# A change to a kernel

A Trainium2 kernel in raw Bass. Each change is traced through the code before it is run; then its result is given, and at the end why.

## The inputs

From the reference program:

~~~python
kernel_name = 'mk_seq_postln_d1_jaxref_r4_d4c86f'
_drawn_inputs = setup_inputs
def setup_inputs(seed: int=0):
    np.random.seed(seed)
    _w = jnp.asarray
    def _L0_attn_setup():
        import jax, jax.numpy as jnp
        import numpy as np
        B, T, D = (2, 512, 1024)
        H = 32
        HKV = 1
        HD = D // H
        key = jax.random.key(seed)
        ks = jax.random.split(key, 9)
        s = lambda fan_in: 1.0 / np.sqrt(fan_in)
        return {'x': jax.random.normal(ks[0], (B, T, D), dtype=jnp.float32), 'wq_w': jax.random.normal(ks[1], (H * HD, D), dtype=jnp.float32) * s(D), 'wq_b': jax.random.normal(ks[2], (H * HD,), dtype=jnp.float32) * 0.02, 'wk_w': jax.random.normal(ks[3], (HKV * HD, D), dtype=jnp.float32) * s(D), 'wk_b': jax.random.normal(ks[4], (HKV * HD,), dtype=jnp.float32) * 0.02, 'wv_w': jax.random.normal(ks[5], (HKV * HD, D), dtype=jnp.float32) * s(D), 'wv_b': jax.random.normal(ks[6], (HKV * HD,), dtype=jnp.float32) * 0.02, 'wo_w': jax.random.normal(ks[7], (D, H * HD), dtype=jnp.float32) * s(H * HD), 'wo_b': jax.random.normal(ks[8], (D,), dtype=jnp.float32) * 0.02}
    _L0_attn_in = _L0_attn_setup()
    def _L0_ffn_setup():
        import jax, jax.numpy as jnp
        import numpy as np
        FP8_MAX = 448.0
        EPS = 1e-12
        key = jax.random.key(seed)
        kx, kw = jax.random.split(key)
        x = jax.random.normal(kx, (8, 512, 1024), dtype=jnp.float32)
        weight = jax.random.normal(kw, (1024, 1024), dtype=jnp.float32) * 0.02
        return {'x': x, 'weight': weight}
    _L0_ffn_in = _L0_ffn_setup()
    _d = {'L0_attn_x': _L0_attn_in['x'], 'L0_attn_wq_w': _L0_attn_in['wq_w'], 'L0_attn_wq_b': _L0_attn_in['wq_b'], 'L0_attn_wk_w': _L0_attn_in['wk_w'], 'L0_attn_wk_b': _L0_attn_in['wk_b'], 'L0_attn_wv_w': _L0_attn_in['wv_w'], 'L0_attn_wv_b': _L0_attn_in['wv_b'], 'L0_attn_wo_w': _L0_attn_in['wo_w'], 'L0_attn_wo_b': _L0_attn_in['wo_b'], 'L0_ffn_weight': _L0_ffn_in['weight']}
    _x0 = _d['L0_attn_x']
    _d['L0_attn_x'] = jax.random.normal(jax.random.fold_in(jax.random.key(seed), 1), (2, 2048, 1024), dtype=_x0.dtype)
    del _x0
    return _d
def setup_inputs(seed=0):
    import zlib
    import numpy as np
    out = dict(_drawn_inputs(seed))
    spreads = {}
    factors = {'L0_attn_wq_b': 31.818, 'L0_attn_wk_b': 64.0, 'L0_attn_wo_b': 3.015}
    for name, (base, spread) in spreads.items():
        noise = np.random.default_rng([zlib.crc32(name.encode()), seed]).standard_normal(out[name].shape)
        drawn = base * np.exp(spread * noise) if base else spread * noise
        out[name] = jnp.asarray(drawn.astype(out[name].dtype))
    for name, factor in factors.items():
        out[name] = (out[name] * factor).astype(out[name].dtype)
    return out
~~~

## The kernel

This version passes the check below. Parts that the changes do not touch are left out, as marked.

~~~python
from contextlib import ExitStack
import concourse.bass as bass
from concourse import mybir
F32 = mybir.dt.float32
F32R = mybir.dt.float32r
BF16 = mybir.dt.bfloat16
I32 = mybir.dt.int32
ALU = mybir.AluOpType
ACT = mybir.ActivationFunctionType
AX = mybir.AxisListType
RMAX = bass.bass_isa.ReduceOp.max
P = 128
FP8_MAX = 448.0
# ... lines 14 to 17 left out
def build(nc, x_t, x, w_qkv, b_qkv, w_o, b_o, w_f, out, B, T, H):
    D = x.shape[1]
    HD = D // H
    KT = D // P
    NB = 512
    TB = B * T // NB
    JB = T // NB
    QT = NB // P
    TT = T // P
    TILES = B * TT
    HG = P // HD
    G = H // HG
    MT = G + 1
    NH = D // 512
    SR = 3 * HD
    SM = SR + 2
    SCALE = float(HD) ** -0.5
    SAFE_NORMS = (EXP_SAFE / SCALE) ** 2
    SLOTS = QT
    REPS = HD // HG
    FIXED = 4 + HG
    LN = 7
    LN2 = 6
    assert KT == B * G // 2
# ... lines 42 to 49 stand in the diff
    x_tiles = x.rearrange("(n p) d -> n p d", p=P)
    out_tiles = out.rearrange("(n p) d -> n p d", p=P)
    ctx = ExitStack()
    def sem(name):
        return ctx.enter_context(nc.semaphore(name))
    with ctx:
# ... lines 56 to 68 stand in the diff
            xt_raw = sb("xt_raw", [P, KT, NB], F32, s)
            xt_hi = sb("xt_hi", [P, 2, KT, NB], F32R, s)
            xt_lo0 = sb("xt_lo0", [P, KT, NB], F32R, s)
            with ExitStack() as s_stage:
                w_stage = sb("w_stage", [P, 2, KT, P], F32, s_stage)
# ... lines 74 to 91 stand in the diff
        with ExitStack() as s:
            wo_hi = sb("wo_hi", [P, KT, D], F32R, s)
# ... lines 94 to 110 stand in the diff
                end_res = sb("end_res", [P, QT, D], F32, s_end)
# ... lines 112 to 125 stand in the diff
            wf_lo = sb("wf_lo", [P, KT, D], F32R, s)
            s.enter_context(nc.sbuf_tensor("res_place", [P, D], F32))
            wf = sb("wf", [P, KT, D], F32, s)
            x1 = sb("x1", [P, 4, D], F32, s)
            x_sim = sb("x_sim", [P, 2, D], F32, s)
            xs_hi = sb("xs_hi", [P, 2, KT, P], F32R, s)
            xs_lo = sb("xs_lo", [P, 2, KT, P], F32R, s)
            y2 = sb("y2", [P, 2, D], F32, s)
            stats2 = sb("stats2", [P, 2, NH, 6], F32, s)
            moments2 = sb("moments2", [P, 2, 4], F32, s)
        bank = ctx.enter_context(nc.psum_tensor("bank", [P, 8, 512], F32))
        Y_BANK, DEN_BANK, KV_BANK = 7, 6, 6
# ... lines 138 to 147 left out
        qkv_done = sem("qkv_done")
        raw_ready = sem("raw_ready")
        sq_ready = sem("sq_ready")
        norm_done = sem("norm_done")
        norm_read = sem("norm_read")
        hi_cut = sem("hi_cut")
        lo_cut = sem("lo_cut")
# ... lines 155 to 161 stand in the diff
        k_sq = sem("k_sq")
# ... lines 163 to 174 stand in the diff
        m_turned = sem("m_turned")
        m_hi_cut, m_lo_cut = sem("m_hi_cut"), sem("m_lo_cut")
        m_sent = sem("m_sent")
        attend_go = sem("attend_go")
        wo_in = [sem(f"wo_in{i}") for i in range(4)]
# ... lines 180 to 186 stand in the diff
        masked = sem("masked")
        pv_done = sem("pv_done")
        acc_done = sem("acc_done")
        den_done = sem("den_done")
        den_read = sem("den_read")
        spread_done = sem("spread_done")
# ... lines 193 to 199 left out
        end_in = [sem(f"end_in{t}") for t in range(QT)]
        res_ready = sem("res_ready")
        ln1 = sem("ln1")
        x1_sent = sem("x1_sent")
        end_sent = sem("end_sent")
        piece_in = sem("piece_in")
        piece_clip = sem("piece_clip")
        piece_sent = sem("piece_sent")
# ... lines 208 to 215 left out
        t_lo = sem("t_lo")
        f_done = sem("f_done")
# ... lines 218 to 221 left out
        SEQ_GROUPS = JB * G
        def key_tiles(j):
            return QT * (j + 1)
        def group(b, j, gp, r):
            return b * SEQ_GROUPS + (j * G + r) + gp * 2
# ... lines 227 to 229 left out
        def projected(b, j, gp):
            return b * TT + (j - 1) * QT + gp
        def stored_alone(b, j, gp):
            return b * (TT - QT) + (j - 1) * QT + gp
        def first_query(j, t):
            return P * max(0, t - QT * j)
        def pairs_of_groups(eng, b, body):
            for j in range(JB):
                first, last = int(j == 0), int(j == JB - 1)
# ... lines 239 to 250 left out
        def wait_apart(eng, semaphore, value):
            eng.wait_ge(semaphore, value)
            eng.sem_inc(passed, 1)
        def one(ap):
            return ap.rearrange("p a n -> p (a n)")
# ... lines 256 to 259 left out
        def _(sp):
# ... lines 261 to 266 left out
            for half in range(2):
                k = slice(half * KT // 2, (half + 1) * KT // 2)
                sp.dma_start(xt_raw[:, k], x_t[0, :, k]).then_inc(xt_in, 16)
                sp.wait_ge(xt_in, 16 * (half + 1))
            for m in range(1, MT):
                load_w(m)
            sp.dma_start(wf_tile[:], w_f[:, 0]).then_inc(wf_tile_in, 16)
            with sp.Fori(1, TB) as tb:
                for half in range(2):
                    k = slice(half * KT // 2, (half + 1) * KT // 2)
                    sp.wait_ge(xt_cut, tb * 2 + (half + 1))
                    sp.dma_start(xt_raw[:, k], x_t[bass.ds(tb, 1), :, k].rearrange("a p k n -> p (a k) n")).then_inc(xt_in, 16)
                    wait_apart(sp, xt_in, tb * 32 + 16 * (half + 1))
                sp.wait_ge(wf_tile_read, tb + 1)
                sp.dma_start(wf_tile[:], one(w_f[:, bass.ds(tb, 1)])).then_inc(wf_tile_in, 16)
# ... lines 282 to 290 stand in the diff
            sp.sem_inc(project_over, 1)
            needed = sp.value_load(flag[0:1, 0:1], min_val=0, max_val=1)
# ... lines 293 to 302 stand in the diff
                            head = bass.ds(hp * 2 + r, 1)
                            sp.wait_ge(m_turned, n + 1)
                            for rows, src in ((0, q_hi_m), (HD, q_lo_m), (2 * HD, q_hi_m)):
                                sp.dma_start(q_m[rows:rows + HD, r].bitcast(F32).rearrange("p (t n) -> p t n", n=NB),
# ... lines 307 to 345 stand in the diff
                pairs_of_groups(sp, b, body)
                for t in range(QT):
                    tile = projected(b, JB, t)
                    if t == 0:
# ... lines 350 to 356 stand in the diff
            sp.wait_ge(x1_sent, 16 * (TILES - B * QT + 1))
            for r in range(4):
                sp.dma_start(x1[:, r], x1_d[r]).then_inc(x1_in[r], 16)
            sp.wait_ge(end_sent, 16 * QT * (B + 1))
            with sp.Fori(1, TILES // 4) as i:
                for r in range(4):
                    sp.wait_ge(f_read, i * 4 + r + 1)
                    sp.dma_start(x1[:, r], x1_d[bass.ds(i * 4 + r, 1)].rearrange("a p d -> p (a d)")).then_inc(x1_in[r], 16)
# ... lines 365 to 367 left out
        def _(pool):
            pool.sem_inc(xt_cut, 2)
            nc.gpsimd.memset(ident[:], 0.0).then_inc(consts, 1)
            nc.gpsimd.memset(mask_bf[:], 0.0).then_inc(consts, 1)
# ... lines 372 to 375 left out
            nc.gpsimd.affine_select(out=ident[:], in_=ident[:], compare_op=ALU.not_equal, fill=1.0,
                                    base=0, pattern=[[-1, P]], channel_multiplier=1).then_inc(consts, 1)
            nc.gpsimd.affine_select(out=mask_bf[:], in_=mask_bf[:], compare_op=ALU.is_ge, fill=MASKED,
                                    base=0, pattern=[[-1, P]], channel_multiplier=1).then_inc(consts, 1)
            for h in range(HG):
                pool.wait_ge(consts, 7 + h)
# ... lines 382 to 387 stand in the diff
                wait_apart(pool, done, before + (NH + 2))
                nc.gpsimd.tensor_tensor(moments[:, 2:3], moments[:, 1:2], exponent[:], ALU.pow).then_inc(done, 1)
            def cut_x(i, r):
                tb = i * 2 + r
                wait_apart(pool, qkv_done, tb * MT + MT)
                if r == 1:
                    pool.wait_ge(w_cut, MT)
                for half in range(2):
                    k = slice(half * KT // 2, (half + 1) * KT // 2)
# ... lines 397 to 400 left out
                    nc.gpsimd.tensor_tensor(xt_lo[r][:, k], xt_raw[:, k], xt_hi[:, r, k].bitcast(F32), ALU.subtract).then_inc(xt_cut, 1)
            cut_x(0, 1)
            with pool.Fori(1, TB // 2) as i:
                for r in range(2):
                    cut_x(i, r)
# ... lines 406 to 428 stand in the diff
                    if j > 0:
                        tile = projected(b, j, gp)
                        wait_apart(pool, att_hi_cut, tile + 1)
                        heads = att[:, (j - 1) % 2 * G:(j - 1) % 2 * G + G, bass.ds(gp * P, P)]
                        nc.gpsimd.tensor_tensor(att_lo[:], heads, att_hi[:].bitcast(F32), ALU.subtract).then_inc(att_cut, 1)
                    for r in range(2):
                        n, s0 = group(b, j, gp, r), step(b, j, gp, r)
                        for i in range(QT):
                            t = QT * j + i
                            off = first_query(j, t)
                            wait_apart(pool, p_done, s0 * 2 + (2 * t + 4))
                            tri = prob[:, t % SLOTS, :, off:off + P]
                            nc.gpsimd.affine_select(out=tri, in_=tri, compare_op=ALU.is_ge, fill=0.0, base=0,
                                                    pattern=[[0, HG], [1, P]], channel_multiplier=-1).then_inc(masked, 1)
                        if j > 0 and r == 0:
                            pool.wait_ge(res_in, stored_alone(b, j, gp) * 16 + 16)
                            nc.gpsimd.tensor_tensor(res[:], res[:], bo[:], ALU.add).then_inc(res_ready, 1)
# ... lines 446 to 448 left out
                for t in range(QT):
                    tile = projected(b, JB, t)
                    pool.wait_ge(att_hi_cut, tile + 1)
                    heads = att[:, (JB - 1) % 2 * G:(JB - 1) % 2 * G + G, t * P:(t + 1) * P]
# ... lines 453 to 480 left out
        def _(act):
# ... lines 482 to 499 left out
            def send(tb, m):
                act.wait_ge(lo_cut, tb * G + (m + 3))
                rows = slice(m * P, (m + 1) * P)
                act.dma_start(q_hi_d[bass.ds(tb, 1), rows].rearrange("a p n -> p (a n)"), part_hi[:, m % 2].bitcast(F32)).then_inc(part_sent[m % 2], 16)
                act.dma_start(q_lo_d[bass.ds(tb, 1), rows].rearrange("a p n -> p (a n)"), part_lo[:, m % 2].bitcast(F32)).then_inc(part_sent[m % 2], 16)
            def add_bias(tb, m, at):
                act.wait_ge(qkv_done, tb * MT + (at + 1 + 2 * MT))
                if m == G:
                    nc.scalar.activation(one(kv[:, bass.ds(tb, 1)]), bank[:, KV_BANK], ACT.Identity, bias=bias[:, m:m + 1]).then_inc(raw_ready, 1)
                else:
                    u = tb * G + m
                    act.wait_ge(lo_cut, u + 1)
                    nc.scalar.activation(raw[:, m % 2], bank[:, m % 2], ACT.Identity, bias=bias[:, m:m + 1]).then_inc(raw_ready, 1)
                    act.wait_ge(norm_done, u + 1)
                    nc.scalar.activation(sq[:, m % 2], bank[:, m % 2], ACT.Square, bias=bias[:, m:m + 1]).then_inc(sq_ready, 1)
            with act.Fori(0, TB - 1) as tb:
                for m in range(MT):
                    add_bias(tb, m, m)
                    if m >= 1:
                        send(tb, m - 1)
            def square_keys(tb):
                act.wait_ge(centred, tb // JB + 1)
# ... lines 522 to 532 stand in the diff
                if m >= 1:
                    send(TB - 1, m - 1)
# ... lines 535 to 547 stand in the diff
            act.wait_ge(qkv_done, (TB + 2) * MT)
            act.dma_start(bo[:], b_o).then_inc(bo_in, 16)
            for k in range(4):
                upper_wo(k)
            for k in range(4, KT):
                act.wait_ge(wo_cut, k - 3)
# ... lines 554 to 558 left out
            with act.If(needed == 1):
                act.sem_inc(m_sent, 32 * JB)
                with act.Fori(0, B) as b:
                    with act.Fori(0, H) as h:
                        act.wait_ge(m_lo_cut, b * H + h + 2)
                        for c, part in ((0, max_hi), (1, max_lo)):
                            for j in range(JB):
                                act.dma_start(max_d[c].rearrange("t h (q p) -> (t h) q p", p=P)[bass.ds(b * (JB * H) + j * H + h, 1)].rearrange("a q p -> (a q) p"),
                                              part[j * QT:(j + 1) * QT].bitcast(F32)).then_inc(m_sent, 16)
            with act.Fori(0, B) as b:
                act.wait_ge(end_sent, b * (16 * QT) + 16 * QT)
                act.wait_ge(ln1, b * (TT * LN) + LN)
                def body(j, gp, first, last):
                    for r in range(2):
                        s0 = step(b, j, gp, r)
                        for t in range(key_tiles(j)):
                            off = first_query(j, t)
                            act.wait_ge(pv_done, s0 + (t + 1))
                            act.wait_ge(acc_done, s0 + (t + 1))
                            for p in range(2):
                                act.wait_ge(s_done, s0 * 2 + (2 * t + p + 2))
                                nc.scalar.activation(prob[:, t % SLOTS, 2 * p:2 * p + 2, off:NB], bank[:, 2 * p:2 * p + 2, off:NB],
                                                     ACT.Exp, scale=SCALE).then_inc(p_done, 1)
                            if t == 1 and not (first and r == 0):
                                act.wait_ge(pv_done, s0 + SLOTS)
                                nc.scalar.activation(group_before(j, gp, r), bank[:, 4 + (1 - r)], ACT.Copy).then_inc(pv_moved, 1)
                            if j > 0 and r == 0 and t == key_tiles(j) // 2 - 1:
# ... lines 586 to 591 stand in the diff
                nc.scalar.activation(att[:, (JB - 1) % 2 * G + G - 1], bank[:, 5], ACT.Copy).then_inc(pv_moved, 1)
                def end_store(t):
                    tile = projected(b, JB, t)
                    act.wait_ge(ln1, tile * LN + (LN + 6))
                    act.dma_start(x1_d[bass.ds(tile, 1)].rearrange("a p d -> p (a d)"), end_res[:, t]).then_inc(end_sent, 16)
                for t in range(QT):
                    act.wait_ge(att_ready, b * SEQ_GROUPS + (SEQ_GROUPS + 2))
                    act.wait_ge(y_done, projected(b, JB, t) * 2 + 2)
                    heads = att[:, (JB - 1) % 2 * G:(JB - 1) % 2 * G + G, t * P:(t + 1) * P]
                    nc.scalar.activation(end_hi[:, t % 2], heads, ACT.Copy).then_inc(att_hi_cut, 1)
                    if t >= 2:
                        end_store(t - 2)
                end_store(QT - 2)
                end_store(QT - 1)
# ... lines 606 to 609 left out
            def upper(r, n):
                act.wait_ge(t_done, n + 3)
                act.wait_ge(f_done, n + 1)
                nc.scalar.activation(xs_hi[:, r % 2].rearrange("p k n -> p (k n)"),
                                     bank[:, 2 * (r % 2):2 * (r % 2) + 2].rearrange("p k n -> p (k n)"), ACT.Copy).then_inc(t_hi, 1)
# ... lines 615 to 628 left out
        def _(dve):
# ... lines 630 to 661 left out
            def cut_queries(tb, m, at):
# ... lines 663 to 667 left out
                nc.vector.tensor_tensor(part_lo[:, m % 2], raw[:, m % 2], part_hi[:, m % 2].bitcast(F32), ALU.subtract).then_inc(lo_cut, 1)
                if m >= 1:
                    norm(tb, m - 1)
                if m == 1:
                    dve.wait_ge(wf_tile_in, tb * 16 + 16)
                    nc.vector.tensor_reduce(amax_w[:, bass.ds(tb, 1)], wf_tile[:], AX.X, ALU.max, apply_absolute_value=True).then_inc(wf_tile_read, 1)
            def sum_keys(tb, at):
                dve.wait_ge(raw_ready, tb * MT + (at + 3))
                nc.vector.reduce_sum(centre_part[0:SR, bass.ds(tb, 1)], one(kv[0:SR, bass.ds(tb, 1)]), AX.X).then_inc(k_summed, 1)
            with dve.Fori(0, TB - 1) as tb:
# ... lines 678 to 681 left out
            def centre_keys(b):
                keys = kv[0:SR, b * JB:(b + 1) * JB]
                dve.wait_ge(k_summed, TB + 2 * b)
                nc.vector.reduce_sum(centre[0:SR, b:b + 1], centre_part[0:SR, b * JB:(b + 1) * JB], AX.X).then_inc(k_summed, 1)
                dve.wait_ge(k_summed, TB + 2 * b + 1)
                nc.vector.tensor_scalar(centre[0:SR, b:b + 1], centre[0:SR, b:b + 1], 1.0 / T, None, ALU.mult).then_inc(k_summed, 1)
                dve.wait_ge(k_summed, TB + 2 * b + 2)
# ... lines 689 to 696 stand in the diff
            sum_keys(TB - 1, 0)
            for m in range(G):
                cut_queries(TB - 1, m, m + 1)
                if m < 2:
                    centre_keys(m)
                if m == 2:
                    dve.wait_ge(v_turned, 1)
                    nc.vector.tensor_copy(v_t[:].rearrange("p t q d -> p (t q d)"), bank[:, 4:6].rearrange("p a n -> p (a n)")).then_inc(v_copied, 1)
# ... lines 705 to 712 left out
            nc.vector.memset(small[:, 0:3], 0.0).then_inc(bound_steps, 1)
            dve.wait_ge(bound_steps, 1)
            nc.vector.tensor_reduce(small[:, 0:1], norms[:, :, 0:G], AX.XY, ALU.max).then_inc(bound_steps, 1)
            nc.vector.tensor_reduce(small[0:HD, 1:2], one(norms[0:HD, :, G:MT]), AX.X, ALU.max).then_inc(bound_steps, 1)
            nc.vector.tensor_reduce(small[:, 2:3], amax_w[:], AX.X, ALU.max).then_inc(bound_steps, 1)
# ... lines 718 to 763 left out
            with dve.Fori(0, B) as b:
                def body(j, gp, first, last):
                    for r in range(2):
                        n, s0 = group(b, j, gp, r), step(b, j, gp, r)
                        NT = key_tiles(j)
                        dve.wait_ge(den_done, n + 1)
                        for t in range(NT):
                            off = first_query(j, t)
                            if t >= 1:
                                dve.wait_ge(p_done, s0 * 2 + (2 * t + 4))
                                if t >= QT * j:
                                    dve.wait_ge(masked, n * QT + (t - QT * j + 1))
                                new = prob[:, t % SLOTS, :, off:NB]
                                if t == 1:
                                    if off > 0:
                                        nc.vector.tensor_copy(acc[:, r, :, 0:off], prob[:, 0, :, 0:off])
                                    nc.vector.tensor_tensor(acc[:, r, :, off:NB], prob[:, 0, :, off:NB], new, ALU.add).then_inc(acc_done, 2)
                                else:
                                    dve.wait_ge(acc_done, s0 + (t + SLOTS))
                                    nc.vector.tensor_tensor(acc[:, r, :, off:NB], acc[:, r, :, off:NB], new, ALU.add).then_inc(acc_done, 1)
                            if t == 2 and not (first and r == 0):
                                invert(n - 1)
                            if t == 3 and not (first and r == 0):
                                normalise_group(n - 1, group_before(j, gp, r))
# ... lines 788 to 796 stand in the diff
                                    add_residual(res[:], tile, 0, Y_BANK)
                                if r == 1 and t == min(NT // 2 + 4, NT - 1):
                                    add_residual(res[:], tile, 1, Y_BANK)
                                    dve.wait_ge(y_read, tile * 2 + 4)
                                    moments_of(res[:], stats[:, 0], moments[:, 0], ln1, tile * LN + LN)
                                if r == 1 and t == NT - 1:
                                    normalise(res[:], moments[:, 0], ln1, tile * LN + LN)
                                    largest(res[:], tile)
                pairs_of_groups(dve, b, body)
                invert(b * SEQ_GROUPS + (SEQ_GROUPS - 1))
                normalise_group(b * SEQ_GROUPS + (SEQ_GROUPS - 1), att[:, (JB - 1) % 2 * G + G - 1])
                def end_normalise(t):
                    tile = projected(b, JB, t)
                    normalise(end_res[:, t], moments[:, t % 2], ln1, tile * LN + LN)
# ... lines 811 to 871 left out
        def _(pe):
# ... lines 873 to 886 left out
            def project(tb, r, m):
# ... lines 888 to 892 left out
                dst = bank[:, m % 2 if m < G else KV_BANK]
                for k in range(KT):
                    if k % (KT // 2) == 0:
                        pe.wait_ge(xt_cut, tb * 2 + (2 + k // (KT // 2) + 1))
                    for a, c in THREE:
                        last = nc.tensor.matmul(dst, (w_hi, w_lo)[a][:, m, k], (xt_hi[:, r], xt_lo[r])[c][:, k],
# ... lines 899 to 909 left out
            def turn_values():
                pe.wait_ge(raw_ready, (TB - 1) * MT + 3)
                for tt in range(TILES):
                    tb, q = tt // QT, tt % QT
                    last = nc.tensor.transpose(bank[:, 4 + tt // (TILES // 2), tt % (TILES // 2) * HD:(tt % (TILES // 2) + 1) * HD],
                                               kv[SR:P, tb, q * P:(q + 1) * P], ident[SR:P, SR:P])
                last.then_inc(v_turned, 1)
            def key_norm(tb):
# ... lines 918 to 920 left out
                nc.tensor.matmul(bank[:, 6 + tb % 2], head_sum[0:HD, :], k_square[0:HD, tb % 2], start=True, stop=True).then_inc(k_norm_done, 1)
# ... lines 922 to 931 left out
            norm(TB - 1, G - 1)
            pe.wait_ge(flag_ready, 1)
            needed = pe.value_load(flag[0:1, 0:1], min_val=0, max_val=1)
# ... lines 935 to 941 stand in the diff
                            pe.wait_ge(m_q_in[r], b * (48 * H // 2) + hp * 48 + 48)
                            for q in range(TT):
                                pe.wait_ge(m_s_read, n * TT + (q + 1))
                                if q == 0:
                                    pe.wait_ge(m_lo_cut, n + 1)
                                queries = q_m[:, r, q * P:(q + 1) * P]
                                for c in range(q // 4 + 1):
# ... lines 949 to 961 stand in the diff
                for i in range(len(todo) * part // parts, len(todo) * (part + 1) // parts):
                    k, a, c = todo[i]
                    last = nc.tensor.matmul(bank[:, y_bank], (hi, lo)[a][:, k], (wo_hi, wo_lo)[c][:, k, cols],
# ... lines 965 to 977 stand in the diff
                    for h in range(HG):
                        for c in range(QT):
                            last = nc.tensor.matmul(bank[c * HD:(c + 1) * HD, DEN_BANK, 0:P], head_col[:, h], acc[:, r, h, c * P:(c + 1) * P],
                                                    start=(h == 0), stop=(h == HG - 1), skip_group_check=True)
                    last.then_inc(den_done, 1)
                def spread_out(n):
                    pe.wait_ge(den_read, n + 1)
# ... lines 985 to 991 stand in the diff
                    NT = key_tiles(j)
                    for r in range(2):
                        n, s0 = group(b, j, gp, r), step(b, j, gp, r)
                        for t in range(NT):
                            if t + 1 < NT:
                                scores(s0, j, r, t + 1)
                            elif not (last_pair and r == 1):
                                pe.wait_ge(q_in, n * 64 + 128)
                                scores(s0 + NT, 0, 1 - r, 0)
                            off = first_query(j, t)
                            if t == 0:
                                pe.wait_ge(pv_moved, n + 1)
                            pe.wait_ge(p_done, s0 * 2 + (2 * t + 4))
# ... lines 1005 to 1011 stand in the diff
                                pe.wait_ge(acc_done, s0 + SLOTS)
                                denominators(n - 1, 1 - r)
                            if t == 3 and not (first and r == 0):
                                spread_out(n - 1)
                            if j > 0 and t in (window := projection_steps(j, r)):
                                if t == window[0]:
                                    tile = projected(b, j, gp)
                                    pe.wait_ge(wo_cut, KT)
                                    pe.wait_ge(att_cut, tile + 1)
                                    pe.wait_ge(y_read, tile * 2 + (r + 2))
                                half_projection(att_hi, att_lo, r, Y_BANK, t - window[0], len(window))
                pairs_of_groups(pe, b, body)
                pe.wait_ge(acc_done, (b + 1) * SEQ_STEPS + SLOTS)
                denominators(b * SEQ_GROUPS + (SEQ_GROUPS - 1), 1)
                spread_out(b * SEQ_GROUPS + (SEQ_GROUPS - 1))
                for t in range(QT):
                    tile = projected(b, JB, t)
                    pe.wait_ge(att_cut, tile + 1)
                    for half in range(2):
                        if t == 0 and half == 0:
                            pe.wait_ge(y_read, tile * 2 + 2)
                            pe.wait_ge(att_ready, b * SEQ_GROUPS + (SEQ_GROUPS + 2))
# ... lines 1034 to 1036 left out
            def turn(r, n):
                pe.wait_ge(sim_ready, n * 2 + 2)
                pe.wait_ge(t_lo, n + 1)
                for k in range(KT):
                    last = nc.tensor.transpose(bank[:, 2 * (r % 2) + k // 4, (k % 4) * P:(k % 4 + 1) * P], x_sim[:, r % 2, k * P:(k + 1) * P], ident[:])
                last.then_inc(t_done, 1)
            def product(r, n):
                pe.wait_ge(t_lo, n + 3)
                pe.wait_ge(f_read, n + 3)
                for h in range(NH):
                    cols = slice(h * 512, (h + 1) * 512)
                    for k in range(KT):
                        pe.wait_ge(wf_cut, k + 1)
                        for a, c in THREE:
                            last = nc.tensor.matmul(bank[:, 4 + 2 * (r % 2) + h], (xs_hi, xs_lo)[a][:, r % 2, k], (wf_hi, wf_lo)[c][:, k, cols],
# ... lines 1052 to 1066 left out
def kernel(L0_attn_x, L0_attn_wq_w, L0_attn_wq_b, L0_attn_wk_w, L0_attn_wk_b, L0_attn_wv_w, L0_attn_wv_b,
# ... lines 1068 to 1072 left out
    B, T, D = x.shape
# ... lines 1074 to 1077 left out
    blocks = flat.reshape(-1, 512, kt, P).transpose(0, 3, 2, 1)
# ... lines 1079 to 1095 left out
~~~

## The check

Each version is built for the chip and then run in the instruction-level simulator with its race detector on. The run must end, and the outputs must be finite and agree with the reference within bounds. A version can fail by a data race, a semaphore race, a deadlock, NaN or inf, wrong values, a read of memory that it has not written, or a refusal by the build. The simulator fills memory that was never written with NaN and refuses most reads of bytes that still belong to an earlier tile.

## Change 1, to the kernel above

~~~diff
--- before.py
+++ after.py
@@ -42,8 +42,6 @@
     assert HG == 4 and NH == 2 and TB == KT and G == 2 * QT and JB % 2 == 0 and TILES % 4 == 0
     q_hi_d = nc.dram_tensor("q_hi_d", (TB, H * HD, NB), F32).ap()
     q_lo_d = nc.dram_tensor("q_lo_d", (TB, H * HD, NB), F32).ap()
-    k_st_d = nc.dram_tensor("k_st_d", (TB, SR, NB), F32).ap()
-    v_d = nc.dram_tensor("v_d", (TB, P, QT, HD), F32).ap()
     max_d = nc.dram_tensor("max_d", (2, TB, H, NB), F32).ap()
     wf_sim_d = nc.dram_tensor("wf_sim_d", (P, KT, D), F32).ap()
     x1_d = nc.dram_tensor("x1_d", (TILES, P, D), F32).ap()
@@ -56,13 +54,16 @@
         def sb(name, shape, dt=F32, stack=ctx):
             return stack.enter_context(nc.sbuf_tensor(name, shape, dt))
         ident = sb("ident", [P, P])
-        ident_bf = sb("ident_bf", [P, P], BF16)
-        mask_bf = sb("mask_bf", [P, P], BF16)
         amax_x = sb("amax_x", [P, TILES])
         amax_w = sb("amax_w", [P, KT])
         small = sb("small", [P, 32])
         exponent = sb("exponent", [P, 1])
         flag = sb("flag", [P, 1], I32)
+        v_t = sb("v_t", [P, TB, QT, HD])
+        head_col = sb("head_col", [P, HG, HD])
+        spread = sb("spread", [P, QT, P])
+        stats = sb("stats", [P, 2, NH, 6])
+        moments = sb("moments", [P, 2, 4])
         with ExitStack() as s:
             w_hi = sb("w_hi", [P, MT, KT, P], F32R, s)
             w_lo = sb("w_lo", [P, MT, KT, P], F32R, s)
@@ -74,18 +75,18 @@
             xt_lo1 = sb("xt_lo1", [P, KT, NB], F32R, s)
             kv = sb("kv", [P, TB, NB], F32, s)
             bias = sb("bias", [P, MT], F32, s)
+            ident_bf = sb("ident_bf", [P, P], BF16, s)
+            mask_bf = sb("mask_bf", [P, P], BF16, s)
             head_sum = sb("head_sum", [P, P], F32R, s)
             raw = sb("raw", [P, 2, NB], F32, s)
             sq = sb("sq", [P, 2, NB], F32R, s)
             part_hi = sb("part_hi", [P, 2, NB], F32R, s)
             part_lo = sb("part_lo", [P, 2, NB], F32R, s)
             wf_tile = sb("wf_tile", [P, D], F32, s)
-            v_t = sb("v_t", [P, TB, QT, HD], F32, s)
             norms = sb("norms", [P, TB, MT], F32, s)
             centre = sb("centre", [P, B], F32, s)
             centre_part = sb("centre_part", [P, TB], F32, s)
             zeros = sb("zeros", [P, NB], F32, s)
-            k_top = sb("k_top", [P, 2, NB], F32R, s)
             k_square = sb("k_square", [P, 2, NB], F32R, s)
             xt_lo = (xt_lo0, xt_lo1)
             wo_stage = xt_raw[:].rearrange("p (s a) n -> p s (a n)", s=4)
@@ -94,17 +95,18 @@
             bo = sb("bo", [P, D], F32, s)
             wo_lo = sb("wo_lo", [P, KT, D], F32R, s)
             res = sb("res", [P, D], F32, s)
+            att_hi = sb("att_hi", [P, KT, P], F32R, s)
+            att_lo = sb("att_lo", [P, KT, P], F32R, s)
+            r_den = sb("r_den", [P, P], F32, s)
+            s.enter_context(nc.sbuf_tensor("wo_stage_rest", [P, 2 * D - P], F32))
+            q_st = sb("q_st", [SM, 2, HG, NB], F32R, s)
             acc = sb("acc", [P, 2, HG, NB], F32, s)
+            keys = sb("keys", [SM, TB, NB], F32R, s)
             with ExitStack() as s_maxima:
                 q_m = sb("q_m", [SR, 2, T], F32R, s_maxima)
-                k_m = sb("k_m", [SR, T], F32R, s_maxima)
                 row_max = sb("row_max", [P, TT], F32, s_maxima)
                 max_hi = sb("max_hi", [TT, P], F32R, s_maxima)
                 max_lo = sb("max_lo", [TT, P], F32R, s_maxima)
-            k_st = sb("k_st", [SM, T], F32R, s)
-            v_sb = sb("v_sb", [P, TT, HD], F32, s)
-            q_st = sb("q_st", [SM, 2, HG, NB], F32R, s)
-            att = sb("att", [P, 2 * G, NB], F32, s)
             with ExitStack() as s_prob:
                 prob = sb("prob", [P, SLOTS, HG, NB], F32, s_prob)
             with ExitStack() as s_end:
@@ -112,14 +114,7 @@
                 end_hi = sb("end_hi", [P, 2, KT, P], F32R, s_end)
                 end_lo = sb("end_lo", [P, 2, KT, P], F32R, s_end)
             s.enter_context(nc.sbuf_tensor("prob_place", [P, SLOTS, HG, NB], F32))
-            head_col = sb("head_col", [P, HG, HD], F32, s)
-            spread = sb("spread", [P, QT, P], F32, s)
-            r_den = sb("r_den", [P, P], F32, s)
-            wf_piece = sb("wf_piece", [P, D], F32, s)
-            att_hi = sb("att_hi", [P, KT, P], F32R, s)
-            att_lo = sb("att_lo", [P, KT, P], F32R, s)
-            stats = sb("stats", [P, 2, NH, 6], F32, s)
-            moments = sb("moments", [P, 2, 4], F32, s)
+            att = sb("att", [P, 2 * G, NB], F32, s)
         with ExitStack() as s:
             wf_hi = sb("wf_hi", [P, KT, D], F32R, s)
             s.enter_context(nc.sbuf_tensor("bo_place", [P, D], F32))
@@ -155,7 +150,6 @@
         part_sent = [sem("part_sent0"), sem("part_sent1")]
         k_summed = sem("k_summed")
         centred = sem("centred")
-        k_top_cut = sem("k_top_cut")
         k_hi_cut = sem("k_hi_cut")
         k_lo_cut = sem("k_lo_cut")
         v_copied = sem("v_copied")
@@ -163,12 +157,10 @@
         k_norm_done = sem("k_norm_done")
         k_norm_read = sem("k_norm_read")
         v_turned = sem("v_turned")
-        kv_sent = sem("kv_sent")
         bound_steps = sem("bound_steps")
         bound_all = sem("bound_all")
         flag_ready = sem("flag_ready")
         project_over = sem("project_over")
-        m_k_in = sem("m_k_in")
         m_q_in = [sem("m_q_in0"), sem("m_q_in1")]
         m_s_done = sem("m_s_done")
         m_s_read = sem("m_s_read")
@@ -180,7 +172,6 @@
         wo_hi_cut, wo_cut = sem("wo_hi_cut"), sem("wo_cut")
         bo_in = sem("bo_in")
         fixed = sem("fixed")
-        kv_in = sem("kv_in")
         q_in = sem("q_in")
         s_done = sem("s_done")
         p_done = sem("p_done")
@@ -282,9 +273,21 @@
             sp.wait_ge(xt_cut, 2 * TB + 2)
             for k in range(4):
                 sp.dma_start(wo_stage[:, k], w_o[:, k]).then_inc(wo_in[k], 16)
+            q_hi_h = q_hi_d.rearrange("t (h p) n -> (t h) p n", p=HD)
+            q_lo_h = q_lo_d.rearrange("t (h p) n -> (t h) p n", p=HD)
+            max_h = max_d.rearrange("c t h n -> c (t h) n")
+            def load_queries(n, slot):
+                heads = bass.ds(n * HG, HG)
+                sp.dma_start(q_st[0:HD, slot].bitcast(F32), q_hi_h[heads].rearrange("h p n -> p h n")).then_inc(q_in, 16)
+                sp.dma_start(q_st[HD:2 * HD, slot].bitcast(F32), q_lo_h[heads].rearrange("h p n -> p h n")).then_inc(q_in, 16)
+                sp.dma_start(q_st[2 * HD:SR, slot].bitcast(F32), q_hi_h[heads].rearrange("h p n -> p h n")).then_inc(q_in, 16)
+            def load_maxima(n, slot):
+                sp.dma_start(q_st[SR:SM, slot].bitcast(F32), max_h[:, bass.ds(n * HG, HG)]).then_inc(q_in, 16)
+                wait_apart(sp, q_in, n * 64 + 64)
             for s in part_sent:
-                sp.wait_ge(s, 32 * (TB * G // 2 + 1))
-            sp.wait_ge(kv_sent, 16 * (B + 1))
+                sp.wait_ge(s, 32 * (G // 2 + 1))
+            sp.wait_ge(qkv_done, (TB + 1) * MT)
+            load_queries(0, 0)
             sp.wait_ge(zeros_sent, 32 * H * TB // P)
             sp.wait_ge(flag_ready, 1)
             sp.wait_ge(qkv_done, (TB + 2) * MT)
@@ -293,10 +296,10 @@
             with sp.If(needed == 1):
                 q_hi_m = q_hi_d.rearrange("t (h p) n -> h p t n", p=HD)
                 q_lo_m = q_lo_d.rearrange("t (h p) n -> h p t n", p=HD)
+                for s in part_sent:
+                    sp.wait_ge(s, 32 * (TB * G // 2 + 1))
                 with sp.Fori(0, B) as b:
                     blocks = bass.ds(b * JB, JB)
-                    sp.wait_ge(m_turned, b * H + 2)
-                    sp.dma_start(k_m[:].bitcast(F32).rearrange("r (t n) -> r t n", n=NB), k_st_d[blocks].rearrange("t r n -> r t n")).then_inc(m_k_in, 16)
                     with sp.Fori(0, H // 2) as hp:
                         for r in range(2):
                             n = b * H + r + hp * 2
@@ -307,39 +310,34 @@
                                              src[head, :, blocks].rearrange("a p t n -> (a p) t n")).then_inc(m_q_in[r], 16)
                 sp.wait_ge(m_sent, 32 * JB * (B * H + 1))
             sp.sem_inc(attend_go, 1)
-            q_hi_h = q_hi_d.rearrange("t (h p) n -> (t h) p n", p=HD)
-            q_lo_h = q_lo_d.rearrange("t (h p) n -> (t h) p n", p=HD)
-            max_h = max_d.rearrange("c t h n -> c (t h) n")
-            def load_q(n, slot):
-                heads = bass.ds(n * HG, HG)
-                sp.dma_start(q_st[0:HD, slot].bitcast(F32), q_hi_h[heads].rearrange("h p n -> p h n")).then_inc(q_in, 16)
-                sp.dma_start(q_st[HD:2 * HD, slot].bitcast(F32), q_lo_h[heads].rearrange("h p n -> p h n")).then_inc(q_in, 16)
-                sp.dma_start(q_st[2 * HD:SR, slot].bitcast(F32), q_hi_h[heads].rearrange("h p n -> p h n")).then_inc(q_in, 16)
-                sp.dma_start(q_st[SR:SM, slot].bitcast(F32), max_h[:, heads]).then_inc(q_in, 16)
-                wait_apart(sp, q_in, n * 64 + 64)
-            with sp.Fori(0, B) as b:
-                sp.wait_ge(den_done, b * SEQ_GROUPS + 2)
-                blocks = bass.ds(b * JB, JB)
-                sp.dma_start(k_st[0:SR].bitcast(F32).rearrange("r (t n) -> r t n", n=NB), k_st_d[blocks].rearrange("t r n -> r t n")).then_inc(kv_in, 16)
-                sp.dma_start(v_sb[:].rearrange("p (t q) d -> p t (q d)", q=QT), v_d[blocks].rearrange("t p q d -> p t (q d)")).then_inc(kv_in, 16)
-                load_q(b * SEQ_GROUPS, 0)
+            load_maxima(0, 0)
+            for b in range(B):
                 def body(j, gp, first, last):
                     if j == 0:
                         piece = b * (G // 2) + gp
                         sp.wait_ge(piece_sent, piece * 16 + 16)
-                        sp.dma_start(wf_piece[:], one(w_f[:, bass.ds(piece, 1)])).then_inc(piece_in, 16)
+                        if b > 0:
+                            sp.wait_ge(x1_sent, stored_alone(b, 1, 0) * 16 + 16)
+                            sp.wait_ge(ln1, (projected(b, 1, 0) - QT) * LN + LN)
+                        sp.dma_start(res[:], one(w_f[:, bass.ds(piece, 1)])).then_inc(piece_in, 16)
                     if j > 0:
                         tile = projected(b, j, gp)
                         sp.wait_ge(x1_sent, stored_alone(b, j, gp) * 16 + 16)
+                        if j == 1:
+                            sp.wait_ge(piece_sent, (b + 1) * (G // 2) * 16 + 16)
                         sp.wait_ge(ln1, tile * LN + LN)
                         sp.dma_start(res[:], x_tiles[bass.ds(tile, 1)].rearrange("a p d -> p (a d)")).then_inc(res_in, 16)
                     for r in range(2):
-                        if not (last and r == 1):
+                        if not (b == B - 1 and last and r == 1):
                             sp.wait_ge(s_done, step(b, j, gp, r) * 2 + 1)
-                            load_q(group(b, j, gp, r) + 1, 1 - r)
+                            load_queries(group(b, j, gp, r) + 1, 1 - r)
+                            load_maxima(group(b, j, gp, r) + 1, 1 - r)
+                        if b == 0 and first and r == 0:
+                            for s in part_sent:
+                                sp.wait_ge(s, 32 * (TB * G // 2 + 1))
                         if j == 0 and r == 0:
                             sp.wait_ge(piece_clip, piece * 2 + 2)
-                            sp.dma_start(one(wf_sim_d[:, bass.ds(piece, 1)]), wf_piece[:]).then_inc(piece_sent, 16)
+                            sp.dma_start(one(wf_sim_d[:, bass.ds(piece, 1)]), res[:]).then_inc(piece_sent, 16)
                     if j > 0:
                         sp.wait_ge(ln1, tile * LN + (LN + 6))
                         sp.dma_start(x1_d[bass.ds(tile, 1)].rearrange("a p d -> p (a d)"), res[:]).then_inc(x1_sent, 16)
@@ -350,7 +348,7 @@
                         sp.wait_ge(pv_done, (b + 1) * SEQ_STEPS + SLOTS)
                         sp.wait_ge(acc_done, (b + 1) * SEQ_STEPS + SLOTS)
                     sp.dma_start(end_res[:, t], x_tiles[bass.ds(tile, 1)].rearrange("a p d -> p (a d)")).then_inc(end_in[t], 16)
-            sp.wait_ge(den_done, B * SEQ_GROUPS + 2)
+            sp.wait_ge(spread_done, B * SEQ_GROUPS)
             sp.wait_ge(piece_sent, 16 * (KT + 1))
             for k in range(KT):
                 sp.dma_start(wf[:, k], wf_sim_d[:, k]).then_inc(wf_in[k], 16)
@@ -382,6 +380,13 @@
                 nc.gpsimd.memset(head_sum[h * HD:(h + 1) * HD, h * HD:(h + 1) * HD].bitcast(F32), 1.0).then_inc(consts, 1)
             pool.wait_ge(consts, 7 + HG)
             nc.gpsimd.tensor_copy(ident_bf[:], ident[:]).then_inc(consts, 1)
+            nc.gpsimd.memset(head_col[:], 0.0).then_inc(fixed, 1)
+            nc.gpsimd.memset(spread[:], 0.0).then_inc(fixed, 1)
+            pool.wait_ge(fixed, 2)
+            for h in range(HG):
+                nc.gpsimd.memset(head_col[:, h, h * REPS:(h + 1) * REPS], 1.0).then_inc(fixed, 1)
+            nc.gpsimd.affine_select(out=spread[:].rearrange("p c (h d) -> p (c h) d", d=HD), in_=spread[:].rearrange("p c (h d) -> p (c h) d", d=HD),
+                                    compare_op=ALU.not_equal, fill=1.0, base=0, pattern=[[-REPS, QT * HG], [0, HD]], channel_multiplier=1).then_inc(fixed, 1)
             def inverse_deviation(moments, done, before):
                 wait_apart(pool, done, before + (NH + 1))
                 nc.gpsimd.tensor_scalar(moments[:, 1:2], moments[:, 1:2], LN_EPS, None, ALU.add).then_inc(done, 1)
@@ -406,23 +411,12 @@
             for pair in range(TB // 2):
                 blocks = slice(2 * pair, 2 * pair + 2)
                 pool.wait_ge(k_sq, 2 * pair + 2)
-                if pair >= 1:
-                    pool.wait_ge(k_lo_cut, pair)
-                nc.gpsimd.tensor_copy(k_top[2 * HD:SR], kv[2 * HD:SR, blocks]).then_inc(k_top_cut, 1)
-                nc.gpsimd.tensor_copy(kv[0:2 * HD, blocks].bitcast(F32R), kv[0:2 * HD, blocks]).then_inc(k_hi_cut, 1)
+                nc.gpsimd.tensor_copy(keys[0:SR, blocks], kv[0:SR, blocks]).then_inc(k_hi_cut, 1)
+            nc.gpsimd.memset(keys[SR:SM].bitcast(F32), -1.0).then_inc(fixed, 1)
+            pool.wait_ge(fixed, FIXED)
             pool.wait_ge(bound_steps, 4)
             nc.gpsimd.partition_all_reduce(small[:, 3:6], small[:, 0:3], P, RMAX).then_inc(bound_all, 1)
             pool.wait_ge(attend_go, 1)
-            nc.gpsimd.memset(k_st[SR:SM].bitcast(F32), -1.0).then_inc(fixed, 1)
-            pool.wait_ge(fixed, 1)
-            nc.gpsimd.memset(head_col[:], 0.0).then_inc(fixed, 1)
-            nc.gpsimd.memset(spread[:], 0.0).then_inc(fixed, 1)
-            pool.wait_ge(fixed, 3)
-            for h in range(HG):
-                nc.gpsimd.memset(head_col[:, h, h * REPS:(h + 1) * REPS], 1.0).then_inc(fixed, 1)
-            nc.gpsimd.affine_select(out=spread[:].rearrange("p c (h d) -> p (c h) d", d=HD), in_=spread[:].rearrange("p c (h d) -> p (c h) d", d=HD),
-                                    compare_op=ALU.not_equal, fill=1.0, base=0, pattern=[[-REPS, QT * HG], [0, HD]], channel_multiplier=1).then_inc(fixed, 1)
-            pool.wait_ge(fixed, FIXED)
             pool.wait_ge(bo_in, 16)
             with pool.Fori(0, B) as b:
                 def body(j, gp, first, last):
@@ -522,11 +516,6 @@
                 if tb >= 2:
                     act.wait_ge(k_norm_done, tb - 1)
                 nc.scalar.activation(k_square[0:HD, tb % 2], kv[0:HD, tb], ACT.Square).then_inc(k_sq, 1)
-            def send_keys(b):
-                act.wait_ge(k_hi_cut, JB // 2 * (b + 1))
-                act.wait_ge(k_lo_cut, JB // 2 * (b + 1))
-                blocks = slice(b * JB, (b + 1) * JB)
-                act.dma_start(k_st_d[blocks].rearrange("t r n -> r t n"), kv[0:SR, blocks]).then_inc(kv_sent, 16)
             add_bias(TB - 1, G, 0)
             for m in range(G):
                 add_bias(TB - 1, m, m + 1)
@@ -535,13 +524,7 @@
                 if 2 <= m < 6:
                     square_keys(2 * m - 4)
                     square_keys(2 * m - 3)
-                if m == 3:
-                    act.wait_ge(v_copied, 1)
-                    act.dma_start(v_d.rearrange("t p q d -> p t (q d)"), v_t[:].rearrange("p t q d -> p t (q d)")).then_inc(kv_sent, 16)
-                if m == 6:
-                    send_keys(0)
             send(TB - 1, G - 1)
-            send_keys(1)
             def upper_wo(k):
                 act.wait_ge(wo_in[k % 4], 16 * (k // 4 + 1))
                 nc.scalar.activation(wo_hi[:, k], wo_stage[:, k % 4], ACT.Copy).then_inc(wo_hi_cut, 1)
@@ -586,6 +569,7 @@
                                 act.wait_ge(att_ready, b * SEQ_GROUPS + (j * G + 2))
                                 act.wait_ge(y_done, projected(b, j, gp) * 2 + 4)
                                 heads = att[:, (j - 1) % 2 * G:(j - 1) % 2 * G + G, bass.ds(gp * P, P)]
+                                act.wait_ge(wo_cut, KT)
                                 nc.scalar.activation(att_hi[:], heads, ACT.Copy).then_inc(att_hi_cut, 1)
                 pairs_of_groups(act, b, body)
                 act.wait_ge(pv_done, (b + 1) * SEQ_STEPS + SLOTS)
@@ -689,8 +673,8 @@
                 nc.vector.tensor_scalar(keys, keys, centre[0:SR, b:b + 1], None, ALU.subtract).then_inc(centred, 1)
             def lower_keys(pair):
                 blocks = slice(2 * pair, 2 * pair + 2)
-                dve.wait_ge(k_top_cut, pair + 1)
-                nc.vector.tensor_tensor(kv[2 * HD:SR, blocks].bitcast(F32R), kv[2 * HD:SR, blocks], k_top[2 * HD:SR].bitcast(F32), ALU.subtract).then_inc(k_lo_cut, 1)
+                dve.wait_ge(k_hi_cut, pair + 1)
+                nc.vector.tensor_tensor(keys[2 * HD:SR, blocks], kv[2 * HD:SR, blocks], keys[2 * HD:SR, blocks].bitcast(F32), ALU.subtract).then_inc(k_lo_cut, 1)
             def key_norm(tb):
                 dve.wait_ge(k_norm_done, tb + 1)
                 nc.vector.reduce_max(norms[:, tb, G:MT], bank[:, 6 + tb % 2], AX.X).then_inc(k_norm_read, 1)
@@ -788,9 +772,9 @@
                             if j == 0 and r == 0 and t == 2:
                                 piece = b * (G // 2) + gp
                                 dve.wait_ge(piece_in, piece * 16 + 16)
-                                nc.vector.tensor_scalar(wf_piece[:], wf_piece[:], small[:, 15:16], FP8_MAX, ALU.mult, ALU.min).then_inc(piece_clip, 1)
+                                nc.vector.tensor_scalar(res[:], res[:], small[:, 15:16], FP8_MAX, ALU.mult, ALU.min).then_inc(piece_clip, 1)
                                 dve.wait_ge(piece_clip, piece * 2 + 1)
-                                nc.vector.tensor_scalar(wf_piece[:], wf_piece[:], -FP8_MAX, None, ALU.max).then_inc(piece_clip, 1)
+                                nc.vector.tensor_scalar(res[:], res[:], -FP8_MAX, None, ALU.max).then_inc(piece_clip, 1)
                             if j > 0:
                                 tile = projected(b, j, gp)
                                 if r == 1 and t == 1:
@@ -935,7 +919,6 @@
             with pe.If(needed == 1):
                 pe.sem_inc(m_turned, 2)
                 with pe.Fori(0, B) as b:
-                    wait_apart(pe, m_k_in, b * 16 + 16)
                     with pe.Fori(0, H // 2) as hp:
                         for r in range(2):
                             n = b * H + r + hp * 2
@@ -949,13 +932,15 @@
                                     own = c == q // 4
                                     width = (q % 4 + 1) * P if own else 512
                                     dst = bank[:, 4 * (q % 2) + c]
-                                    nc.tensor.matmul(dst[:, 0:width], queries, k_m[:, c * 512:c * 512 + width], start=True, stop=not own)
+                                    nc.tensor.matmul(dst[:, 0:width], queries, one(keys[0:SR, bass.ds(b * JB + c, 1), 0:width]), start=True, stop=not own)
                                     if own:
                                         last = nc.tensor.matmul(dst[:, width - P:width], ident_bf[:], mask_bf[:], start=False, stop=True)
                                 last.then_inc(m_s_done, 1)
                             pe.wait_ge(m_s_read, n * TT + (TT + 2))
                             nc.tensor.transpose(bank[0:TT, 0, 0:P], row_max[:], ident[:]).then_inc(m_turned, 1)
             pe.wait_ge(fixed, FIXED)
+            pe.wait_ge(k_lo_cut, TB // 2)
+            pe.wait_ge(v_copied, 1)
             def half_projection(hi, lo, half, y_bank, part, parts):
                 todo = [(k, a, c) for k in range(KT) for a, c in THREE]
                 cols = slice(half * 512, (half + 1) * 512)
@@ -965,13 +950,13 @@
                                             start=(i == 0), stop=(i == len(todo) - 1), skip_group_check=True)
                 if part == parts - 1:
                     last.then_inc(y_done, 1)
-            with pe.Fori(0, B) as b:
+            for b in range(B):
                 def scores(s0, j, slot, t):
                     off = first_query(j, t)
                     for p in range(2):
                         pe.wait_ge(p_done, s0 * 2 + (2 * t + p + 1))
                         for h in (2 * p, 2 * p + 1):
-                            last = nc.tensor.matmul(bank[:, h, off:NB], k_st[:, t * P:(t + 1) * P], q_st[:, slot, h, off:NB], start=True, stop=True)
+                            last = nc.tensor.matmul(bank[:, h, off:NB], keys[:, b * JB + t // QT, t % QT * P:(t % QT + 1) * P], q_st[:, slot, h, off:NB], start=True, stop=True)
                         last.then_inc(s_done, 1)
                 def denominators(n, r):
                     pe.wait_ge(att_ready, n + 2)
@@ -985,7 +970,6 @@
                     for c in range(QT):
                         last = nc.tensor.matmul(bank[:, DEN_BANK, c * P:(c + 1) * P], spread[:, c], r_den[:], start=True, stop=True)
                     last.then_inc(spread_done, 1)
-                wait_apart(pe, kv_in, b * 32 + 32)
                 pe.wait_ge(q_in, b * (SEQ_GROUPS * 64) + 64)
                 scores(b * SEQ_STEPS, 0, 0, 0)
                 def body(j, gp, first, last_pair):
@@ -1005,7 +989,7 @@
                             if t >= QT * j:
                                 pe.wait_ge(masked, n * QT + (t - QT * j + 1))
                             for h in range(HG):
-                                last = nc.tensor.matmul(bank[h * HD:(h + 1) * HD, 4 + r, off:NB], v_sb[:, t], prob[:, t % SLOTS, h, off:NB],
+                                last = nc.tensor.matmul(bank[h * HD:(h + 1) * HD, 4 + r, off:NB], v_t[:, b * JB + t // QT, t % QT], prob[:, t % SLOTS, h, off:NB],
                                                         start=(t == 0), stop=(t == NT - 1), skip_group_check=True)
                             last.then_inc(pv_done, 1)
                             if t == 1 and not (first and r == 0):
~~~

### Trace

1. Hunks in order.
   - DRAM: `k_st_d` and `v_d` go.
   - SBUF, persistent: `v_t`, `head_col`, `spread`, `stats`, `moments`.
   - SBUF, phase one: `ident_bf` and `mask_bf` enter, `k_top` leaves.
   - SBUF, phase two: `att_hi`, `att_lo`, `r_den` and a filler lie under `wo_stage`. `q_st`, `acc` and `att` move, `keys` enters. `k_m`, `k_st`, `v_sb` and `wf_piece` go.
   - Semaphores: `k_top_cut`, `kv_sent`, `m_k_in`, `kv_in` go.
   - SP: early `load_queries(0, 0)`, split `load_maxima`, Python loop over b, `res` for weight pieces, the `wf` load waits on `spread_done`.
   - Pool: constants earlier; `keys` copies.
   - ACT: key and value sends removed, `wo_cut` wait added.
   - DVE: `lower_keys` on `keys`, clip on `res`.
   - PE: `keys` and `v_t` as operands, waits on `k_lo_cut` and `v_copied`.

2. Space. D=1024, KT=8, TB=8, MT=9, G=8, HG=4, SR=96. Persistent: 512+128+32+128+4+4+4096+512+2048+96+32 = 7592 bytes, 7648 if the 4-byte ones are padded to 32. Phase one: `kv` ends at 172032, and the small tensors add 28012, giving 200044. Phase two: `wo_hi` to 32768, `bo` 36864, `wo_lo` 69632, `res` 73728, `att_hi` 77824, `att_lo` 81920, `r_den` 82432, filler 90112, `q_st` 106496, `acc` 122880, `keys` 139264, `prob` 172032, `att` 204800. The sum is 212448, against about 208 KiB (224 KiB less the 16 KiB scratch, as the Trainium skill's SBUF page counts). It fits by a few hundred bytes.

3. `keys` lies on `xt_lo0` (122880..139264). Could Pool write it while PE still reads? Block 6 is the last in slot 0, as `cut_x` uses tb = i*2 + r. Pool waits `k_sq` for 2; ACT squares after `centred`, DVE centres after `sum_keys(TB - 1, 0)`, which waits for block 7's raw keys. PE issues block 7 after block 6 and its matmuls complete in order. The chain closes it.

4. Contents of `keys`. Pool copies rows 0..95 rounded to F32R; DVE waits `k_hi_cut` pair + 1 and writes rows 64..95 as kv minus the rounded copy. Rows pair high, high, low with queries high, low, high. Rows 96..97 get -1.0. `fixed`: 2 memsets, 4 head memsets, 1 select, 1 for `keys`, making 8 = `FIXED`. PE waits 8, `k_lo_cut` 4 and `v_copied` 1 before attention.

5. The `needed` branch reads `keys` before that `k_lo_cut` wait. Is it ordered? PE has waited `flag_ready`. Pool's all-reduce follows all four copies. The call sites of `lower_keys` are left out; its loads precede the bounds if they sit in lines 705 to 712, before `small` is cleared. The printed lines give no contrary order. `one(keys[..., 0:width])` merges a size-1 dimension, which is a legal view of one run.

6. `v_t`: the DVE copy from banks 4 and 5 puts tile tt at tb = tt//4, q = tt%4. For b=1, t=5, PE reads `v_t[:, 5, 1]`, tile 21 = 16 + 5. Correct. `prob` covers `kv` and `xt_lo1`: the first Exp needs `s_done`, hence `k_lo_cut` 4 and `v_copied`, so every kv reader has finished.

7. `load_queries(0, 0)` writes 90112..98304, under `xt_hi` slot 0. `qkv_done` starts with 18 in hand, so 81 means blocks 0 to 6 are complete. It reads heads 0..3 of block 0; each `part_sent` starts with 32 and gets four pairs of 16+16 from block 0, giving 160, the waited value. Group 1 uses block 0 too. Before group 2 SP waits for the full 1056. `q_in` counts 48 + 16 = 64 per group.

8. Across sequences: b=0's last group, n=31 with r=1, now loads group 32 into slot 0. Its reader, group 30, is finished at `step * 2 + 1`. PE at b=1 waits 2048 + 64 = 2112 = 33*64. At the final group SP skips the load. No missing or surplus increment.

9. `att` covers `part_hi`, `part_lo`, `zeros`, `bias` and the bf16 constants. `part_hi` starts at 181312, inside att index 4, whose write follows group 5's scores; SP loads group 2 and later only after all `part_sent`. `zeros_sent` is waited before the first maxima. The bf16 constants' last PE read is in the branch, before attention on the same queue.

10. `att_hi`, `att_lo` and `r_den` lie on `wo_stage`. `att_hi` waits `wo_cut` 8, and `att_lo` follows `att_hi_cut`. `r_den` is written by DVE's `invert` in the loop. The writer of `wo_cut` is left out; Pool's printed stream has no such work, so it falls to DVE before the loop. `acc` lies on `xt_hi` slot 1, last read by block 7, finished before attention scores.

11. `res` serves two uses. Piece 0 waits `piece_sent` 16, given in advance. At j=1, b=0, SP waits 1*4*16+16 = 80, all four pieces stored; at b=1, 144. At b=1, j=0, it waits `x1_sent` 12*16+16 = 208 and `ln1` (16-4)*7+7 = 91, exactly tiles 0..11 including `largest`. The clip is followed by `piece_clip` piece*2+2 before the store. Does SP block itself? The DVE clip at t=2 needs only `piece_in` and scores whose queries are already loaded. No cycle.

12. Tail. `wf` covers 73728..106496: `att_hi`, `att_lo`, `r_den`, `q_st`. `spread_done` 64 is met only by group 63's spread matmul, after every score and projection on those buffers. `x1` covers `acc`, whose last reads precede the same matmul. `xs_lo` and `y2` now cover `end_res`; formerly only `y2` and the statistics did. The wait on `end_sent` before those writes is left out, perhaps in lines 606 to 609 or DVE's part. The scale needs all tiles' maxima, but the stores' completion cannot be settled here.

13. Weighing: every printed count agrees. The riskiest new access is the `keys` write on `xt_lo0`, closed by `pool.wait_ge(k_sq, 2 * pair + 2)`. What remains is the unseen ordering of `xs_lo` after the end stores, a possible race without printed proof. The forecast is a pass.

Verdict before the run: it passes the check (chance of passing: 77 in 100).

### Result

The version failed with a data race.

~~~text
RaceCondition: Single-core race (core 0)
WRITE(xs_lo) without proper synchronization with prior op READ(end_res) that updates end_sent to 144, but this WRITE only waited on end_sent >= 128. The prior op is SDMA packets on HWDGE queue of Activation (qActDynamicHW) engines 0,1,2,3,4,5,6,7,8,9,10,11,12,13,14,15 (#141 on engine 0).
Prior Instruction I-4102 : ACT DMACopy out=[dt.float32@x1_d_set:R[Activation_tmp_4100][[1024, 128], [1, 1024]], R64[Activation_bcreg1_lo:Activation_bcreg1_hi]] in=[dt.float32@end_res_set:[[4096, 128], [1, 1024]], R64[Activation_bcreg1_lo:Activation_bcreg1_hi]] queue=qActDynamicHW mode=Copy oob_is_err=True cce_op=AluOpType.bypass single_packet=False ant_dge_precooked=True  update:S[end_sent]+=16
Current Instruction I-6317 : DVE TensorTensor wait:S[f_done]>=1 out=[dt.float32r@xs_lo_set:[[2048, 128], [1, 1024]]] in=[dt.float32@bank_set:[[4096, 128], [1, 1024]], dt.float32@xs_hi_set:[[2048, 128], [1, 1024]]] op=AluOpType.subtract  update:S[t_lo]++1
~~~

## Trying a fix

Step 12 found it: `xs_lo` now covers `end_res`. Update 144 is sequence 1's first `end_store`; 128 is sequence 0's total. `xs_lo` reads `xs_hi`, so waiting for 192 in `upper` should order it, likely through `t_hi`, and `y2` through `t_lo` and `product`.

~~~diff
--- before.py
+++ after.py
@@ -593,4 +593,5 @@
                 nc.scalar.activation(wf_hi[:, k], wf[:, k], ACT.Copy).then_inc(wf_hi_cut, 1)
             def upper(r, n):
+                act.wait_ge(end_sent, 16 * QT * (B + 1))
                 act.wait_ge(t_done, n + 3)
                 act.wait_ge(f_done, n + 1)
~~~

`end_sent` starts at 64 and gains 64 per sequence, so 192 means that all eight end stores have landed. ACT issued them earlier and their `ln1` conditions need nothing from `upper`, so no cycle arises. SP already waits for the same total. No space or count changes. The remaining risks are a left-out DVE line that does not follow `t_hi`, and a later fault or wrong value that the race hid; both look small. Chance of passing: 88 in 100.

The patched version passed the check.

The run confirms that the patch cures the fault; it was not run on a chip. The `t_hi` and `t_lo` links were guesses at left-out lines. The pass agrees with them for `xs_lo`, but shows no need for the `y2` link, whose guard may stand in unprinted lines. The wait also holds the first `xs_hi` copy, which lies on `keys`, so its overlap with the last end stores is given up.

## Why change 1 failed

An engine instruction may overwrite a DMA's source only when it is ordered after the DMA's completion. The message reports that this order is missing: the store brings `end_sent` to 144, and the DVE write of `xs_lo` was ordered only after 128. The Trainium skill's DMA page agrees that only the full count shows a DMA finished. A wait on SP protects only what is ordered after it: its wait for 192 follows the first four `x1` loads and does not hold the first write of `xs_lo`.

Before the change `end_res` began at 149504 in the phase, above the end of `xs_lo` at 147456, which lay only on `att`. Now slot 0 of `xs_lo` lies exactly on `end_res[:, 0]`.

On a chip an unfinished store could send overwritten bytes of x1 tile 28. That is likely rare, and not run.

The trace in hindsight. Step 12 reached the place and stopped: "xs_lo and y2 now cover `end_res`", then "the stores' completion cannot be settled here". Its sentence "The wait on `end_sent` before those writes is left out" is false for `xs_lo`: the message shows that no wait for the last stores orders that write, in the printed lines or in the left-out ones. Step 13 then ranked the `keys` write as the riskiest access and forecast a pass.

The printed SP code pointed the other way. It loads four `x1` tiles after waiting for `x1_sent`, and only then waits `end_sent` for 192. Nothing in those lines keeps tile 0 from being turned and cut while a store still reads `end_res`. The old offsets also showed that the unchanged code had no need to guard `xs_lo` against the end stores, because that buffer lay on `att`, which no store reads. A new overlap with no new wait deserved the top rank.

Step 12's appeal to "all tiles' maxima" orders the computation on `end_res`, not the DMA reads that follow. The space sum of step 2, 7648 + 204800 = 212448, recounts correctly.

The patched version keeps the overlap and adds the missing wait on ACT, before the copy whose result the first `xs_lo` write reads.

To carry over. When buffers of an earlier phase are reordered, compute which next-phase buffer lands on each DMA source. Where an engine instruction is the first to write those bytes, check that it is ordered, by its own queue or through another, after the full completion count of every store that reads them. A wait that another queue performs and that the writer does not follow is not enough.
